# A change to a kernel

A Trainium2 kernel in raw Bass. Each change is traced through the code before it is run; then its result is given, and at the end why.

## The inputs

The reference program's inputs, by name, type and shape:

~~~text
L0_attn_x: float32 [8, 512, 256]
L0_attn_w_gate: float32 [256, 4]
L0_attn_w_q: float32 [256, 128]
L0_attn_w_k: float32 [4, 256, 128]
L0_attn_w_v: float32 [4, 256, 256]
L0_attn_w_gk1: float32 [4, 256, 16]
L0_attn_w_gk2: float32 [4, 16, 128]
L0_attn_b_gk: float32 [4, 128]
L0_attn_w_ks: float32 [256, 128]
L0_attn_w_vs: float32 [256, 256]
L0_attn_w_gk1s: float32 [256, 16]
L0_attn_w_gk2s: float32 [16, 128]
L0_attn_b_gks: float32 [128]
L0_attn_w_g: float32 [256, 256]
L0_attn_w_o: float32 [256, 256]
L0_attn_norm_w: float32 [64]
L0_ffn_Ws: float32 [256, 8]
L0_ffn_bs: float32 [8]
L0_ffn_W1: float32 [8, 256, 1024]
L0_ffn_b1: float32 [8, 1024]
L0_ffn_W2: float32 [8, 1024, 256]
L0_ffn_b2: float32 [8, 256]
~~~

## The kernel

This version passes the check below. Parts that the changes do not touch are left out, as marked.

~~~python
from contextlib import ExitStack
from itertools import product
import concourse.bass as bass
from concourse import mybir
F32 = mybir.dt.float32
BF16 = mybir.dt.bfloat16
I32 = mybir.dt.int32
ALU = mybir.AluOpType
ACT = mybir.ActivationFunctionType
AX = mybir.AxisListType
P = 128
B, S, D = 8, 512, 256
NT = B * S // P
TB = S // P
NH, HDK, HDV = 4, 32, 64
M, CAP = 4, 256
LOW = 16
NS = M + 1
SHARED = M
CH = 64
NCH = S // CH
NSH = B
NG = NSH + B * M * CAP // S
MROWS = M * CAP
GATED = 1360.0
E, F = 8, 1024
POOL_DIGITS = 12
NW = 4
KTOP = B * S // E
JT = KTOP // P
FT = F // P
GN = 16.0
EPS = 1e-5
ARENA = 16 * 1024
OUT_OF_RANGE = float(1 << 20)
def pieces(g):
    if g < NSH:
        return ((SHARED, 0, S),)
    m = 2 * ((g - NSH) % 2)
    return ((m, 0, CAP), (m + 1, CAP, S))
def half(c, h):
    at = c if h < 2 else 1 - c
    return slice(CH * at, CH * at + CH)
def routed(b):
    if b < B - 1:
        return range(max(b - 3, 0), b - 2)
    return range(b - 3 if b == B - 1 else b - 2, min(b - 1, B))
def build(nc, x, w_gate, w_q, w_k, w_v, w_gk1, w_gk2, b_gk, w_ks, w_vs, w_gk1s, w_gk2s, b_gks, w_g, w_o,
          norm_w, Ws, bs, W1, b1, W2, b2, out):
    xf = x.rearrange("b s d -> (b s) d")
    outf = out.rearrange("b s d -> (b s) d")
    x_c = [nc.dram_tensor(f"x_c{b}", (MROWS, D), F32, kind="Internal").ap() for b in range(B)]
    o_s = nc.dram_tensor("o_s", (B * S, D), F32, kind="Internal").ap()
    o_m = [nc.dram_tensor(f"o_m{b}", (MROWS, D), F32, kind="Internal").ap() for b in range(B)]
    x_p = nc.dram_tensor("x_p", (B * S, D + E), F32, kind="Internal").ap()
    with ExitStack() as ctx:
        def sb(name, shape, dt=F32):
            return ctx.enter_context(nc.sbuf_tensor(name, shape, dt))
        def sem(name):
            return ctx.enter_context(nc.semaphore(name))
        def sems(name, n):
            return [sem(f"{name}{i}") for i in range(n)]
        attn = ctx.enter_context(nc.psum_tensor("attn", [P, 4, 512], F32))
        flat = [ctx.enter_context(nc.psum_tensor(f"bank{i}", [P, 512], F32)) for i in range(4, 8)]
        bank = [attn[:, i, :] for i in range(4)] + [t[:, :] for t in flat]
        ident = sb("ident", [P, P])
        causal = sb("causal", [P, CH])
        rmask = sb("rmask", [P, S])
        after = sb("after", [P, P])
        ones = sb("ones", [P, P])
        same = sb("same", [P, P])
        below = sb("below", [P, P])
        tile_no = sb("tile_no", [P, NT * E], BF16)
        lane = sb("lane", [P, P], I32)
        zeros = sb("zeros", [P, 2048])
        ibuf = sb("ibuf", [P, B, TB, M], I32)
        lastrow = sb("lastrow", [P, B, TB, M])
        pidx = sb("pidx", [P, 1])
        ones_w = sb("ones_w", [P, NT * E])
        epst = sb("epst", [P, 1])
        wgg = sb("wgg", [P, 2, D + M])
        wo = sb("wo", [P, 2, D])
        nwb = sb("nwb", [P, D])
        wsb = sb("wsb", [P, 2, E])
        bsb = sb("bsb", [P, E])
        b1r = sb("b1r", [E * FT, P])
        b1c = sb("b1c", [P, E * FT])
        b2b = sb("b2b", [P, E, D])
        xT = sb("xT", [P, B, 2, S])
        big = sb("big", [P, NT * D])
# ... lines 91 to 109 left out
        arena_at = [0]
        def carve(shape, dt=F32, of=None):
            n = 1
            for d in shape[1:]:
                n *= d
            words = n * (2 if dt == BF16 else 4) // 4
            ap = arena[:, arena_at[0]:arena_at[0] + words]
            arena_at[0] += words
# ... lines 118 to 125 left out
        dv = lambda name, shape, dt=F32: carve(shape, dt)
# ... lines 127 to 160 left out
        hl = dv("hl", [P, TB * NH])
        hr = dv("hr", [P, TB * NH])
        on = dv("on", [P, TB, D])
        on2 = dv("on2", [P, TB, D])
# ... lines 165 to 199 left out
        idxc = sb("idxc", [P, 2, 16], I32)
        idxs = sb("idxs", [P, E, JT], I32)
        xT_flat = xT[:, :, :, :].rearrange("p b k s -> p (b k s)")
        gs_flat = gs[:, :, :].rearrange("p t d -> p (t d)")
        w_room = [at[:, 4096 * h:4096 * h + 4096] for at in (xT_flat, gs_flat) for h in range(2)]
        w1s = [r[:, 0:2 * F].rearrange("p (k f) -> p k f", k=2) for r in w_room]
        w2s = [r[:, 2 * F:2 * F + FT * D].rearrange("p (f d) -> p f d", f=FT) for r in w_room]
        ht = big[:, :].rearrange("p (r f t) -> p r f t", r=2, f=FT)
        arena_at[0] = 0
        xe = dv("xe", [P, 3, JT, D + E])
        xet = dv("xet", [P, 2, 2, KTOP])
        yb = dv("yb", [P, JT, D])
        ye = dv("ye", [P, 2, JT, D])
        c_step = sem("c_step")
        c_dve = sem("c_dve")
        wg_in = sem("wg_in")
        w_in = sem("w_in")
        wl_in = sem("wl_in"); w_tp = sem("w_tp"); w_t = sem("w_t"); w_mm = sem("w_mm"); w_z = sem("w_z")
        w_in2 = sem("w_in2")
        zero_st = sem("zero_st")
        x_in = sems("x_in", 4)
        a_st = sem("a_st"); a_mv = sem("a_mv"); a_lnv = sem("a_lnv"); a_rstd = sem("a_rstd")
        a_xn = sem("a_xn")
        a_tp = sem("a_tp"); a_xt = sem("a_xt"); a_g = sem("a_g"); a_eg = sem("a_eg")
        a_lg = sem("a_lg"); a_1 = sem("a_1"); a_2 = sem("a_2"); a_3 = sem("a_3"); a_gs = sem("a_gs")
        r_step = sem("r_step"); r_sub = sem("r_sub"); r_exp = sem("r_exp"); r_rout = sem("r_rout")
# ... lines 226 to 231 left out
        d_f = sem("d_f"); d_ek = sem("d_ek"); d_eq = sem("d_eq"); d_kd = sem("d_kd"); d_qd = sem("d_qd")
        d_kp = sem("d_kp"); d_kt = sem("d_kt"); d_s = sem("d_s"); d_am = sem("d_am"); d_vs = sem("d_vs")
        d_u = sem("d_u"); d_chain = sem("d_chain"); d_t = sem("d_t"); d_o = sem("d_o"); d_ob = sem("d_ob")
        d_st = sems("d_st", 2)
        x_re = sems("x_re", 2)
# ... lines 237 to 244 left out
        s_step = sem("s_step"); s_sub = sem("s_sub"); s_exp = sem("s_exp"); s_p8 = sem("s_p8"); p8_st = sem("p8_st")
        s_tp = sem("s_tp")
        s_bit = sem("s_bit"); s_cand2 = sem("s_cand2"); s_cmp = sem("s_cmp"); s_cnt = sem("s_cnt")
        s_four = sem("s_four"); s_add = sem("s_add"); s_cand = sem("s_cand"); s_base = sem("s_base")
        s_incl = sem("s_incl"); s_offs = sem("s_offs"); s_place = sem("s_place"); s_back = sem("s_back")
        s_digit = sem("s_digit"); s_oh = sem("s_oh"); s_idx = sem("s_idx"); s_idxc = sem("s_idxc")
        idx_in = sems("idx_in", E)
        b1_t = sem("b1_t"); b1_c = sem("b1_c")
        e_w = sems("e_w", NW); e_x = sems("e_x", 3)
        e_tp = sem("e_tp")
        e_xt = sem("e_xt")
        e_h = sem("e_h"); e_gl = sem("e_gl")
        e_y = sem("e_y"); e_yb = sem("e_yb"); e_ye = sem("e_ye")
        e_st = sem("e_st")
        block = ctx.enter_context(nc.Block())
        @block.gpsimd
        def _(pool):
            done = [0]
            def step(ins):
                done[0] += 1
                ins.then_inc(c_step, 1)
                pool.wait_ge(c_step, done[0])
            def select(ap, pattern, base, mult, op=ALU.is_ge, fill=0.0):
                step(nc.gpsimd.affine_select(out=ap, in_=ap, compare_op=op, fill=fill, base=base,
                                             pattern=pattern, channel_multiplier=mult))
            step(nc.gpsimd.memset(zeros[:, :], 0.0))
            step(nc.gpsimd.memset(ident[:, :], 0.0))
            select(ident[:, :], [[-1, P]], 0, 1, ALU.not_equal, 1.0)
            step(nc.gpsimd.memset(epst[:, :], EPS))
            step(nc.gpsimd.memset(ones[:, :], 1.0))
            step(nc.gpsimd.memset(ones_w[:, :], 1.0))
            step(nc.gpsimd.memset(after[:, :], 1.0))
            select(after[:, :], [[-1, P]], -1, 1)
            step(nc.gpsimd.iota(lane[:, :], pattern=[[-1, P]], base=P, channel_multiplier=1))
            step(nc.gpsimd.memset(causal[:, :], 1.0))
            for c in range(2):
                select(causal[CH * c:CH * c + CH, :], [[1, CH]], 0, -1)
            step(nc.gpsimd.memset(rmask[:, :], 1.0))
            step(nc.gpsimd.memset(rmask[:, :].rearrange("p (c t) -> p c t", c=NCH)[:, :, 0:1], 0.0))
            for h in range(2):
                step(nc.gpsimd.iota(ibuf[:, (B // 2) * h:(B // 2) * h + (B // 2), :, :],
                                    pattern=[[0, (B // 2)], [0, TB], [CAP, M]],
                                    base=CAP - 1, channel_multiplier=0))
            step(nc.gpsimd.tensor_copy(lastrow[:, :, :, :], ibuf[:, :, :, :]))
            ib = ibuf[:, :, :, :].rearrange("p a b c -> p (a b c)")
            step(nc.gpsimd.iota(ib[:, 32:33], pattern=[[0, 1]], base=0, channel_multiplier=1))
            step(nc.gpsimd.tensor_copy(pidx[:, :], ib[:, 32:33]))
            step(nc.gpsimd.iota(ib[:, :], pattern=[[0, E // 2], [1, 2], [2, NT // 2]], base=0,
                                channel_multiplier=0))
            for h in range(2):
                step(nc.gpsimd.tensor_copy(tile_no[:, P * h:P * h + P], ib[:, :]))
            for m in range(M):
                step(nc.gpsimd.memset(keyw[:, m:m + 1], float(M - m)))
            step(nc.gpsimd.memset(am[:, :, :, :], 0.0))
            assert done[0] == CONST_STEPS, done[0]
            pool.wait_ge(c_dve, 2)
            nc.gpsimd.tensor_copy(below[:, :], same[:, :]).then_inc(c_step, 1)
            pool.wait_ge(c_step, CONST_STEPS + 1)
            nc.gpsimd.affine_select(out=below[:, :], in_=below[:, :], compare_op=ALU.is_ge, fill=0.0, base=-1,
                                    pattern=[[1, P]], channel_multiplier=-1).then_inc(c_step, 1)
            pool.wait_ge(r_idx, 4)
            pool.wait_ge(zero_st, 16 * B)
            for b in range(B):
                for j in range(TB):
                    for k in range(2):
                        t = b * TB + j
                        nc.gpsimd.indirect_dma_start(
                            x_c[b], bass.IndirectOffsetOnAxis(sidx[:, k, t:t + 1], 0), xn[:, t, :], None,
                            bounds_check=MROWS - 1, oob_is_err=False).then_inc(scat[b // 2], 16)
            for q in range(B // 2):
                pool.wait_ge(scat[q], 16 * 4 * TB)
            for b in range(B):
                pool.wait_ge(d_st[0], 16 * (NSH // 2 + 1 + b))
                pool.wait_ge(d_st[1], 16 * (NSH // 2 + 1 + b))
                if b >= 4:
                    pool.wait_ge(f_oa, b - 3)
                for j in range(TB):
                    for k in range(2):
                        t = b * TB + j
                        nc.gpsimd.indirect_dma_start(
                            og[:, b % 4, k, j, :], None, o_m[b],
                            bass.IndirectOffsetOnAxis(gidx[:, k, t:t + 1], 0),
                            bounds_check=MROWS - 1, oob_is_err=False).then_inc(f_g[b % 4], 16)
            et = lambda a: a.rearrange("p (e t) -> p e t", e=E)
            pool.wait_ge(s_digit, 1)
            for c in range(POOL_DIGITS):
                ins = nc.gpsimd.tensor_scalar(oha[:, :, c, :], et(digit_bf[:, 0, :]), float(c), None, ALU.is_equal)
            ins.then_inc(s_oh, 1)
            pool.wait_ge(p8_st, 32)
            for r in range(2):
                pool.wait_ge(xp_st[r], 16 * B // 2)
                pool.wait_ge(out_st[r], 16 * B // 2)
            def gather(e):
                pool.wait_ge(idx_in[e], 16)
                if e >= 3:
                    pool.wait_ge(e_tp, 2 * (e - 2))
                    pool.wait_ge(e_ye, JT * (e - 2))
                for j in range(JT):
                    nc.gpsimd.indirect_dma_start(
                        xe[:, e % 3, j, :], None, x_p, bass.IndirectOffsetOnAxis(idxs[:, e, j:j + 1], 0),
                        bounds_check=B * S - 1, oob_is_err=False).then_inc(e_x[e % 3], 16)
            gather(0)
            gather(1)
            gather(2)
            for e in range(E):
                if e:
                    pool.wait_ge(e_st, 16 * JT * e)
                for j in range(JT):
                    pool.wait_ge(e_ye, JT * e + j + 1)
                    nc.gpsimd.indirect_dma_start(
                        outf, bass.IndirectOffsetOnAxis(idxs[:, e, j:j + 1], 0), ye[:, e % 2, j, :], None,
                        bounds_check=B * S - 1, oob_is_err=True, compute_op=ALU.add).then_inc(e_st, 16)
                if e + 3 < E:
                    gather(e + 3)
            pool.wait_ge(e_st, 16 * JT * E)
        @block.sync
        def _(sp):
            def load_x(b):
                if b >= 4:
                    sp.wait_ge(a_xn, TB * (b - 3))
                sp.dma_start(xa[:, b % 4, :, :],
                             xf[S * b:S * b + S, :].rearrange("(t p) d -> p t d", p=P)).then_inc(x_in[b % 4], 16)
            for b in range(4):
                load_x(b)
            kp = lambda w: w.rearrange("(k p) n -> p k n", p=P)
            sp.dma_start(wq[:, :, :], kp(w_q)).then_inc(w_in, 16)
            for m in range(NS):
                sp.dma_start(wk[:, m, :, :], kp(w_ks if m == SHARED else w_k[m])).then_inc(w_in, 16)
                sp.dma_start(wv[:, m, :, :], kp(w_vs if m == SHARED else w_v[m])).then_inc(w_in, 16)
            for b in range(4, B):
                load_x(b)
# ... lines 376 to 384 left out
            def load_group(g):
                n = g - NSH
                sp.wait_ge(scat[n // 4], 16 * 4 * TB)
                if n >= 2:
                    sp.wait_ge(d_xp, 2 * (n - 2) + 2)
                else:
                    sp.wait_ge(d_v, 2 * 2)
                rows = x_c[n // 2][S * (n % 2):S * (n % 2) + S, :]
                sp.dma_start(xin[:, n % 2, :, :], rows.rearrange("(t p) d -> p t d", p=P)).then_inc(d_in[n % 2], 16)
            def store_group(g):
                sp.wait_ge(d_ob, g + 1)
                n = g - NSH
                rows = o_s[S * g:S * g + S, :] if g < NSH else o_m[n // 2][S * (n % 2):S * (n % 2) + S, :]
                sp.dma_start(rows.rearrange("(t p) d -> p t d", p=P), ob[:, g % 2, :, :]).then_inc(d_st[g % 2], 16)
            for g in range(NG + 2):
                if g >= 2:
                    store_group(g - 2)
                if NSH <= g + 2 < NG:
                    load_group(g + 2)
            def load_osh(b):
                if b >= 3:
                    sp.wait_ge(f_oa, b - 2)
                sp.dma_start(osh[b % 3], o_s[S * b:S * b + S, :].rearrange("(t p) d -> p t d", p=P))\
                    .then_inc(f_sh[b % 3], 16)
            def load_xr(b):
                if b >= 2:
                    sp.wait_ge(f_x1, 2 * (b - 1))
                sp.dma_start(xr[:, b % 2, :, :], xf[S * b:S * b + S, :].rearrange("(t p) d -> p t d", p=P))\
                    .then_inc(x_re[b % 2], 16)
            for r in range(2):
                sp.wait_ge(d_st[r], 16 * (NG // 2))
            load_osh(0)
            load_osh(1)
# ... lines 418 to 433 left out
            def load_w(e):
                if e == 2:
                    sp.wait_ge(e_tp, 2)
                if e >= NW:
                    sp.wait_ge(e_y, JT * (e - NW + 1))
                sp.dma_start(w1s[e % NW], W1[e].rearrange("(k p) f -> p k f", p=P)).then_inc(e_w[e % NW], 16)
                sp.dma_start(w2s[e % NW], W2[e].rearrange("(f p) d -> p f d", p=P)).then_inc(e_w[e % NW], 16)
# ... lines 441 to 447 left out
            for e in range(E):
                sp.dma_start(idxs[:, e, :], idxc[32 * (e % 4):32 * (e % 4) + 32, e // 4, :]
                             .rearrange("p (l j) -> p l j", j=JT)).then_inc(idx_in[e], 16)
            for e in range(2, E):
                load_w(e)
        @block.scalar
        def _(act):
# ... lines 455 to 482 left out
            def a_copy(t, j):
                act.wait_ge(a_tp, t + 1)
                nc.scalar.activation(xT[:, t // TB, :, P * (t % TB):P * (t % TB) + P],
                                     bank[j % 2][:, 0:D].rearrange("p (k t) -> p k t", k=2),
                                     ACT.Copy).then_inc(a_xt, 1)
            def a_slot(b_std, b_tile):
# ... lines 489 to 493 left out
                if b_tile is not None:
                    for j in range(TB):
# ... lines 496 to 506 left out
                        nc.scalar.activation(eg2[:, j % 2, :], eg1[:, :], ACT.Exp, scale=-1.0).then_inc(a_2, 1)
            a_slot(0, None)
            a_copy(0, 0)
            for b in range(1, B):
                a_slot(b, b - 1)
            a_slot(None, B - 1)
            act.wait_ge(r_sub, 1)
            nc.scalar.activation(rt[1][:, :, :], rt[0][:, :, :], ACT.Exp).then_inc(r_exp, 1)
            def rows_in(g, k):
                n = g - NSH
                act.wait_ge(d_xp, 2 * n + k + 1)
                act.wait_ge(d_v, 2 * (g - 2) + 2)
                nc.scalar.activation(xt[:, n % 2, k, :], bank[4], ACT.Copy).then_inc(d_xt, 1)
            def values(g, h):
                act.wait_ge(d_v, 2 * g + h + 1)
                if g >= 2:
                    act.wait_ge(d_o, g - 1)
                nc.scalar.activation(vv[:, g % 2, 2 * h:2 * h + 2, :],
                                     bank[7].rearrange("p (j d) -> p j d", j=2), ACT.Copy).then_inc(d_vs, 1)
            for g in range(NG + 2):
                if g >= 2:
                    n = g - 2
                    act.wait_ge(d_o, n + 1)
                    if n >= 2:
                        act.wait_ge(d_st[n % 2], 16 * (n // 2))
                    rows = ob[:, n % 2, :, :].rearrange("p j (h v) -> p h j v", h=NH)
                    heads = attn[:, :, 0:TB * HDV].rearrange("p h (j v) -> p h j v", j=TB)
                    nc.scalar.activation(rows[:, 0:2, :, :], heads[:, 0:2, :, :], ACT.Copy)
                    for c in range(2):
                        ins = nc.scalar.activation(rows[CH * c:CH * c + CH, 2:4, :, :],
                                                   heads[half(c, 2), 2:4, :, :], ACT.Copy)
                    ins.then_inc(d_ob, 1)
                if 1 <= g <= NG:
                    n = g - 1
                    act.wait_ge(d_kp, n + 1)
                    if n >= 1:
                        act.wait_ge(d_u, n)
                    nc.scalar.activation(kt[:, :, :].rearrange("p (i j) c -> p i j c", i=2),
                                         attn[:, 2:4, 256:512].rearrange("p i (j c) -> p i j c", j=2),
                                         ACT.Copy).then_inc(d_kt, 1)
                if g < NG:
                    act.wait_ge(d_y, g + 1)
                    if g >= 1:
                        act.wait_ge(d_g, g)
                    nc.scalar.activation(zln[:, :], ybuf[:, :], ACT.Abs).then_inc(d_soft, 1)
                    act.wait_ge(d_soft, 3 * g + 1)
                    nc.scalar.activation(zln[:, :], zln[:, :], ACT.Exp, scale=-1.0).then_inc(d_soft, 1)
                    act.wait_ge(d_soft, 3 * g + 2)
                    nc.scalar.activation(zln[:, :], zln[:, :], ACT.Ln, bias=1.0).then_inc(d_soft, 1)
                    values(g, 0)
                    if NSH <= g + 1 < NG:
                        rows_in(g + 1, 0)
                    values(g, 1)
                    if NSH <= g + 1 < NG:
                        rows_in(g + 1, 1)
                    act.wait_ge(d_fd, g + 1)
                    if g >= 2:
                        act.wait_ge(d_t, g - 1)
                    nc.scalar.activation(fe[:, g % 2, 0:NCH - 1], fd[:, 0:NCH - 1], ACT.Exp, scale=1.0 / GN)\
                        .then_inc(d_f, 1)
                    act.wait_ge(d_hi, g + 1)
                    nc.scalar.activation(ek[:, :], ek[:, :], ACT.Exp, scale=-1.0 / GN).then_inc(d_ek, 1)
                    nc.scalar.activation(eq[:, :], eq[:, :], ACT.Exp, scale=1.0 / GN).then_inc(d_eq, 1)
            def squares(b):
                act.wait_ge(f_oa, b + 1)
                nc.scalar.activation(osq[:, :, :], oa[:, :, :], ACT.Square).then_inc(f_sq, 1)
            def head_rstd(b):
                act.wait_ge(f_hs, b + 1)
                nc.scalar.activation(hl[:, :], hs[:, :], ACT.Ln, bias=epst[:, 0:1], scale=1.0 / HDV)\
                    .then_inc(f_hl, 1)
                act.wait_ge(f_hl, b + 1)
                nc.scalar.activation(hr[:, :], hl[:, :], ACT.Exp, scale=-0.5).then_inc(f_hr, 1)
            def row_rstd(b):
                act.wait_ge(f_mv, b * TB + TB)
                nc.scalar.activation(lnv[:, :], mv[:, :, 1], ACT.Ln, bias=epst[:, 0:1]).then_inc(f_lnv, 1)
                act.wait_ge(f_lnv, b + 1)
                nc.scalar.activation(rstd[:, :], lnv[:, :], ACT.Exp, scale=-0.5).then_inc(f_rstd, 1)
            def norm2(b):
                act.wait_ge(f_shift, b + 1)
                if b >= 2:
                    act.wait_ge(xp_st[b % 2], 16 * (b // 2))
                    act.wait_ge(f_tp2, 2 * b - 2)
                for j in range(TB):
                    nc.scalar.activation(xn2[:, b % 2, j, :], x1[:, b % 2, j, :], ACT.Identity,
                                         bias=shift[:, j:j + 1], scale=rstd[:, j:j + 1]).then_inc(f_xn2, 1)
            def out_t(b):
                for k in range(2):
                    act.wait_ge(f_tp, 2 * b + k + 1)
                    nc.scalar.activation(ont[:, k, :], bank[k][:, :], ACT.Copy).then_inc(f_ont, 1)
            def norm_t(b):
                if b == 0:
                    for r in range(2):
                        act.wait_ge(d_st[r], 16 * (NG // 2))
                for k in range(2):
                    act.wait_ge(f_tp2, 2 * b + k + 1)
                    nc.scalar.activation(xn2t[:, k, :], bank[4 + k][:, :], ACT.Copy).then_inc(f_xt2, 1)
# ... lines 603 to 620 left out
            def rows_t(e, r):
                for k in range(2):
                    act.wait_ge(e_tp, 2 * e + k + 1)
                    nc.scalar.activation(xet[:, r, k, :], bank[k][:, :], ACT.Copy).then_inc(e_xt, 1)
            def e_slot(e, r, first, last, col):
                if not first:
                    act.wait_ge(e_y, JT * (e - 1))
                for f in range(FT):
                    act.wait_ge(e_h, FT * e + f + 1)
                    nc.scalar.activation(ht[:, r, f, :], bank[2 + f % 4][:, :], ACT.Gelu_apprx_tanh,
                                         bias=b1c[:, col(f)]).then_inc(e_gl, 1)
                    if f == 3 and not last:
                        rows_t(e + 1, 1 - r)
# ... lines 634 to 637 left out
        def _(dve):
            def norm_tiles(src, dst, b, st_sem, mv_sem, rs_sem, xn_sem):
                for j in range(TB):
                    nc.vector.bn_stats(st6[:, j, :], src(j)).then_inc(st_sem, 1)
                dve.wait_ge(st_sem, b * TB + TB)
                nc.vector.memset(held[:, :], 0.0)
                for j in range(TB):
                    nc.vector.bn_aggr(mv[:, j, :], st6[:, j, :]).then_inc(mv_sem, 1)
                dve.wait_ge(rs_sem, b + 1)
                for j in range(TB):
                    nc.vector.tensor_scalar(dst(j), src(j), mv[:, j, 0:1], rstd[:, j:j + 1],
                                            ALU.subtract, ALU.mult).then_inc(xn_sem, 1)
            def gate_tiles(b):
                for j in range(TB):
                    t = b * TB + j
                    pg = bank[2 + j % 2]
                    dve.wait_ge(a_2, t + 1)
                    nc.vector.tensor_copy(lg[:, t, :], pg[:, D:D + M]).then_inc(a_lg, 1)
                    if t >= 2:
                        dve.wait_ge(a_gs, t - 1)
                    nc.vector.tensor_tensor(eg3[:, j % 2, :], pg[:, 0:D], eg2[:, j % 2, :], ALU.mult).then_inc(a_3, 1)
                    dve.wait_ge(a_3, t + 1)
                    nc.vector.tensor_tensor(gs[:, t, :], eg3[:, j % 2, :], nwb[:, :], ALU.mult).then_inc(a_gs, 1)
            def norm_a(b):
                dve.wait_ge(x_in[b % 4], 16 * (b // 4 + 1))
                norm_tiles(lambda j: xa[:, b % 4, j, :], lambda j: xn[:, b * TB + j, :], b,
                           a_st, a_mv, a_rstd, a_xn)
# ... lines 665 to 670 left out
            dve.wait_ge(c_step, CONST_STEPS)
            nc.vector.tensor_scalar(lane[:, :], lane[:, :], E - 1, None, ALU.bitwise_and).then_inc(c_dve, 1)
            dve.wait_ge(c_dve, 1)
            nc.vector.tensor_scalar(same[:, :], lane[:, :], 0.0, None, ALU.is_equal).then_inc(c_dve, 1)
            done = [0]
            def step(ins):
                done[0] += 1
                ins.then_inc(r_step, 1)
                dve.wait_ge(r_step, done[0])
# ... lines 680 to 703 left out
            def room():
                dve.wait_ge(r_suf, 1)
                suf = bank[0][:, 0:NT * M].rearrange("p (t m) -> p t m", m=M)
                step(nc.vector.tensor_scalar(rt[0][:, :, :], suf, float(CAP - 1), None, ALU.is_le))
                lastr = lastrow[:, :, :, :].rearrange("p b j m -> p (b j) m")
                step(nc.vector.tensor_tensor(rt[1][:, :, :], lastr, suf, ALU.subtract))
                nc.vector.memset(held[:, :], 0.0).then_inc(r_read, 1)
# ... lines 711 to 723 left out
            def chained(ins):
                chain[0] += 1
                ins.then_inc(d_chain, 1)
                dve.wait_ge(d_chain, chain[0])
            per_chunk = lambda a: a.rearrange("p (c t) -> p c t", c=NCH)
            cum_c, eq_c, ek_c = per_chunk(cum[:, :]), per_chunk(eq[:, :]), per_chunk(ek[:, :])
            def gate_in(g):
                dve.wait_ge(d_z, g + 1)
                z = bank[4]
                if g < NSH:
                    ins = nc.vector.tensor_scalar(ybuf[:, :], z, bcol[:, SHARED:SHARED + 1], None, ALU.add)
                else:
                    m = pieces(g)[0][0]
                    ins = nc.vector.tensor_tensor(ybuf[:, :].rearrange("p (m t) -> p m t", m=2),
                                                  z.rearrange("p (m t) -> p m t", m=2),
                                                  bcol[:, m:m + 2].unsqueeze(2).to_broadcast([P, 2, CAP]), ALU.add)
                ins.then_inc(d_y, 1)
            def masked(g):
                dve.wait_ge(d_s, g + 1)
                if g >= 1:
                    dve.wait_ge(d_o, g)
                nc.vector.copy_predicated(
                    am[:, :, :, :],
                    causal[:, :].bitcast(I32).unsqueeze(1).unsqueeze(1).to_broadcast([P, NH, TB, CH]),
                    attn[:, :, 0:TB * CH].rearrange("p h (j t) -> p h j t", j=TB)).then_inc(d_am, 1)
            def gate_log(g):
                dve.wait_ge(d_soft, 3 * g + 3)
                nc.vector.scalar_tensor_tensor(ybuf[:, :], ybuf[:, :], 0.0, zln[:, :], ALU.min, ALU.subtract)\
                    .then_inc(d_g, 1)
            def states(g):
                dve.wait_ge(d_u, g + 1)
                dve.wait_ge(d_f, g + 1)
                heads = [lo // CH for _, lo, _ in pieces(g)]
                for c in range(NCH - 1):
                    u = bank[c % 2][:, 256 + CH * (c // 2):256 + CH * (c // 2) + CH]
                    if c + 1 in heads:
                        continue
                    if c in heads:
                        chained(nc.vector.tensor_copy(vst[:, c, :], u))
                    else:
                        chained(nc.vector.scalar_tensor_tensor(vst[:, c, :], vst[:, c - 1, :],
                                                               fe[:, g % 2, c - 1:c], u, ALU.mult, ALU.add))
                if g >= 1:
                    dve.wait_ge(d_o, g)
                nc.vector.tensor_tensor(tst[:, 1:NCH, :], vst[:, 0:NCH - 1, :],
                                        fe[:, g % 2, 0:NCH - 1].unsqueeze(2).to_broadcast([P, NCH - 1, HDV]),
                                        ALU.mult).then_inc(d_t, 1)
            def decay(g):
                dve.wait_ge(d_g, g + 1)
                nc.vector.tensor_tensor_scan(cum[:, :], rmask[:, :], ybuf[:, :], 0.0, ALU.mult, ALU.add)\
                    .then_inc(d_decay, 1)
                dve.wait_ge(d_decay, 3 * g + 1)
                mid = cum_c[:, :, CH // 2 - 1:CH // 2]
                nc.vector.tensor_tensor(eq_c, cum_c, mid.to_broadcast([P, NCH, CH]), ALU.subtract).then_inc(d_decay, 1)
                dve.wait_ge(d_decay, 3 * g + 2)
                if g >= 1:
                    dve.wait_ge(d_f, g)
                nc.vector.tensor_tensor(fd[:, 0:NCH - 1].unsqueeze(2), eq_c[:, 0:NCH - 1, CH - 1:CH],
                                        cum_c[:, 1:NCH, CH // 2 - 1:CH // 2], ALU.add).then_inc(d_fd, 1)
                nc.vector.tensor_scalar(eq_c[:, :, 0:CH // 2], eq_c[:, :, 0:CH // 2], GATED, None, ALU.min)\
                    .then_inc(d_decay, 1)
                dve.wait_ge(d_decay, 3 * g + 3)
                nc.vector.tensor_scalar(ek[:, :], eq[:, :], -GATED, None, ALU.max).then_inc(d_hi, 1)
            def decayed(g):
                dve.wait_ge(d_ek, g + 1)
                dve.wait_ge(d_k, g + 1)
                if g >= 1:
                    dve.wait_ge(d_s, g)
                nc.vector.tensor_tensor(kd[:, :], bank[5], ek[:, :], ALU.mult).then_inc(d_kd, 1)
                dve.wait_ge(d_eq, g + 1)
                dve.wait_ge(d_q, g + 1)
                if g >= 2:
                    dve.wait_ge(d_o, g - 1)
                nc.vector.scalar_tensor_tensor(qd[:, g % 2, :], bank[6], float(HDK) ** -0.5, eq[:, :],
                                               ALU.mult, ALU.mult).then_inc(d_qd, 1)
            for g in range(NG + 1):
                if g < NG:
                    gate_in(g)
                if g >= 1:
                    masked(g - 1)
                if g < NG:
                    gate_log(g)
                if g >= 1:
                    states(g - 1)
                if g < NG:
                    decay(g)
                if g == 0:
                    room()
                if g < NG:
                    decayed(g)
                if g < 2:
                    assign(g)
            def combine(b):
                dve.wait_ge(f_sh[b % 3], 16 * (b // 3 + 1))
                dve.wait_ge(f_g[b % 4], 16 * 2 * TB * (b // 4 + 1))
                if b:
                    dve.wait_ge(f_sq, b)
                    dve.wait_ge(f_on, b)
# ... lines 822 to 831 left out
            def head_squares(b):
                dve.wait_ge(f_sq, b + 1)
                nc.vector.tensor_reduce(hs[:, :], osq[:, :, :].rearrange("p j (h v) -> p (j h) v", h=NH),
                                        AX.X, ALU.add).then_inc(f_hs, 1)
            def gated(b):
                dve.wait_ge(f_hr, b + 1)
                nc.vector.tensor_tensor(on[:, :, :].rearrange("p j (h v) -> p (j h) v", h=NH),
                                        oa[:, :, :].rearrange("p j (h v) -> p (j h) v", h=NH),
                                        hr[:, :].unsqueeze(2).to_broadcast([P, TB * NH, HDV]), ALU.mult)\
                    .then_inc(f_on, 1)
                dve.wait_ge(f_on, b + 1)
                if b:
                    dve.wait_ge(f_tp, 2 * b)
                nc.vector.tensor_tensor(on2[:, :, :], on[:, :, :], gs[:, b * TB:b * TB + TB, :], ALU.mult)\
                    .then_inc(f_on2, 1)
            def residual(b):
                if b >= 2:
                    dve.wait_ge(out_st[b % 2], 16 * (b // 2))
                dve.wait_ge(x_re[b % 2], 16 * (b // 2 + 1))
                for q in range(2):
                    dve.wait_ge(f_y, 2 * b + q + 1)
                    nc.vector.tensor_tensor(x1[:, b % 2, 2 * q:2 * q + 2, :],
                                            bank[2 + q][:, :].rearrange("p (j d) -> p j d", j=2),
                                            xr[:, b % 2, 2 * q:2 * q + 2, :], ALU.add).then_inc(f_x1, 1)
            def row_stats(b):
                dve.wait_ge(f_x1, 2 * b + 2)
                if b:
                    dve.wait_ge(f_xn2, TB * b)
                for j in range(TB):
                    nc.vector.bn_stats(st6[:, j, :], x1[:, b % 2, j, :]).then_inc(f_st, 1)
                dve.wait_ge(f_st, b * TB + TB)
                for j in range(TB):
                    nc.vector.bn_aggr(mv[:, j, :], st6[:, j, :]).then_inc(f_mv, 1)
            def norm_shift(b):
                dve.wait_ge(f_rstd, b + 1)
                nc.vector.scalar_tensor_tensor(shift[:, :], mv[:, :, 0], -1.0, rstd[:, :], ALU.mult, ALU.mult)\
                    .then_inc(f_shift, 1)
            def router(b):
                dve.wait_ge(f_l, b + 1)
                nc.vector.tensor_tensor(l8[:, b * TB:b * TB + TB, :],
                                        bank[6 + b % 2][:, 0:TB * E].rearrange("p (j e) -> p j e", e=E),
                                        bsb[:, :].unsqueeze(1).to_broadcast([P, TB, E]), ALU.add).then_inc(f_l8, 1)
            dve.wait_ge(w_in2, 16 * 5)
            for b in range(B + 4):
# ... lines 876 to 890 left out
            def sstep(ins):
                done[0] += 1
                ins.then_inc(s_step, 1)
                dve.wait_ge(s_step, done[0])
# ... lines 895 to 945 left out
            thr = base[:, :].bitcast(F32)
            sstep(nc.vector.tensor_scalar(picked[:, 0, :], pt[:, :], thr, None, ALU.is_gt))
            sstep(nc.vector.tensor_scalar(picked[:, 1, :], pt[:, :], thr, None, ALU.is_equal))
            for k in range(2):
                nc.vector.tensor_tensor_scan(incl[:, k, :], ones_w[:, :], picked[:, k, :], 0.0, ALU.mult, ALU.add)\
# ... lines 951 to 963 left out
            sstep(nc.vector.tensor_scalar(et(posi[:, :]), bank[2][:, 0:NT * E].rearrange("p (t e) -> p e t", e=E),
                                          -1.0, None, ALU.add))
            sstep(nc.vector.tensor_scalar(digit[:, 0, :], posi[:, :], 4, None, ALU.arith_shift_right))
            sstep(nc.vector.tensor_scalar(digit[:, 1, :], posi[:, :], 15, None, ALU.bitwise_and))
            nc.vector.tensor_copy(digit_bf[:, :, :], digit[:, :, :]).then_inc(s_digit, 1)
            dve.wait_ge(s_digit, 1)
            for c in range(16):
                nc.vector.tensor_scalar(ohb[:, :, c, :], et(digit_bf[:, 1, :]), float(c), pidx[:, 0:1],
                                        ALU.is_equal, ALU.mult)
                nc.vector.scalar_tensor_tensor(ohb[:, :, 16 + c, :], et(digit_bf[:, 1, :]), float(c),
                                               et(tile_no[:, :]), ALU.is_equal, ALU.mult)
            for c in range(POOL_DIGITS, 32):
                ins = nc.vector.tensor_scalar(oha[:, :, c, :], et(digit_bf[:, 0, :]), float(c), None, ALU.is_equal)
            ins.then_inc(s_oh, 1)
            dve.wait_ge(s_idx, 1)
            sstep(nc.vector.tensor_copy(cidx[:, :, :], bank[3][:, 0:256].rearrange("p (g c) -> p g c", g=2)))
            for e in range(4):
                q = slice(32 * e, 32 * e + 32)
                nc.vector.scalar_tensor_tensor(idxc[q, :, :], cidx[q, :, 32 * e + 16:32 * e + 32], float(P),
                                               cidx[q, :, 32 * e:32 * e + 16], ALU.mult, ALU.add)\
                    .then_inc(s_idxc, 1)
            for e in range(E):
                r = e % 2
                if e:
                    dve.wait_ge(e_ye, JT * e)
                for j in range(JT):
                    n = JT * e + j
                    dve.wait_ge(e_y, n + 1)
                    nc.vector.tensor_tensor(yb[:, j, :], bank[6 + j % 2][:, 0:D], b2b[:, e, :], ALU.add)\
                        .then_inc(e_yb, 1)
                    dve.wait_ge(e_yb, n + 1)
                    if e >= 2 and j == 0:
                        dve.wait_ge(e_st, 16 * JT * (e - 1))
                    nc.vector.tensor_scalar(ye[:, r, j, :], yb[:, j, :], xe[:, e % 3, j, D + e:D + e + 1], None,
                                            ALU.mult).then_inc(e_ye, 1)
        @block.tensor
        def _(pe):
            pe.wait_ge(c_step, FIRST_STEPS)
            pe.wait_ge(wl_in, 16 * 9)
            for i in range(2 * NS):
                nc.tensor.transpose(bank[4 + i // 4][0:LOW, P * (i % 4):P * (i % 4) + P], w1r[:, i // 2, i % 2, :],
                                    ident[:, :])
            nc.tensor.transpose(bank[7][:, 0:NS], brow[0:NS, :], ident[0:NS, 0:NS]).then_inc(w_tp, 1)
            pe.wait_ge(w_t, 3)
            for i in range(2 * NS):
                ins = nc.tensor.matmul(bank[4 + i // 4][:, P * (i % 4):P * (i % 4) + P], w1t[0:LOW, i // 2, i % 2, :],
# ... lines 1010 to 1012 left out
            def a_transpose(t):
                pe.wait_ge(a_xn, t + 1)
                if t >= 2:
                    pe.wait_ge(a_xt, t - 1)
                for k in range(2):
                    ins = nc.tensor.transpose(bank[t % 2][:, P * k:P * k + P], xn[:, t, P * k:P * k + P],
                                              ident[:, :])
                ins.then_inc(a_tp, 1)
            def a_product(t):
                pe.wait_ge(a_xt, t + 1)
                if t >= 2:
                    pe.wait_ge(a_3, t - 1)
                for k in range(2):
                    ins = nc.tensor.matmul(bank[2 + t % 2][:, 0:D + M], xT[:, t // TB, k, P * (t % TB):P * (t % TB) + P], wgg[:, k, :],
                                           start=(k == 0), stop=(k == 1))
                ins.then_inc(a_g, 1)
# ... lines 1029 to 1036 left out
            def mm(out_, l, r, a=True, z=True):
                return nc.tensor.matmul(out_, l, r, start=a, stop=z, skip_group_check=True)
            def columns(g, k, lo, hi):
                return xT[:, g, k, lo:hi] if g < NSH else xt[:, (g - NSH) % 2, k, lo:hi]
            def channels(dst, w, g):
                for m, lo, hi in pieces(g):
                    for k in range(2):
                        ins = mm(dst[:, lo:hi], w(m)[:, k, :], columns(g, k, lo, hi), k == 0, k == 1)
                return ins
            def gate(g):
                if g >= NSH:
                    pe.wait_ge(d_xt, 2 * (g - NSH) + 2)
                if g >= 1:
                    pe.wait_ge(d_y, g)
                channels(bank[4], lambda m: wz[:, m, :, :], g).then_inc(d_z, 1)
            def keys(g):
                if g >= 1:
                    pe.wait_ge(d_kd, g)
                channels(bank[5], lambda m: wk[:, m, :, :], g).then_inc(d_k, 1)
            def queries(g):
                if g >= 1:
                    pe.wait_ge(d_qd, g)
                channels(bank[6], lambda m: wq[:, :, :], g).then_inc(d_q, 1)
            def values(g, h):
                if g or h:
                    pe.wait_ge(d_vs, 2 * g + h)
                for j in (2 * h, 2 * h + 1):
                    m = [p[0] for p in pieces(g) if p[1] <= P * j < p[2]][0]
                    for k in range(2):
                        ins = mm(bank[7][:, D * (j % 2):D * (j % 2) + D], columns(g, k, P * j, P * j + P),
                                 wv[:, m, k, :], k == 0, k == 1)
                ins.then_inc(d_v, 1)
            def rows_t(g, k):
                n = g - NSH
                if k == 0:
                    pe.wait_ge(d_in[n % 2], 16 * (n // 2 + 1))
                    pe.wait_ge(d_y, g)
                else:
                    pe.wait_ge(d_xt, 2 * n + 1)
                for j in range(TB):
                    ins = nc.tensor.transpose(bank[4][:, P * j:P * j + P], xin[:, n % 2, j, P * k:P * k + P],
                                              ident[:, :])
                ins.then_inc(d_xp, 1)
            def keys_t(g):
                pe.wait_ge(d_kd, g + 1)
                if g >= 1:
                    pe.wait_ge(d_ob, g)
                for j in range(TB):
                    ins = nc.tensor.transpose(bank[2 + j // 2][:, 256 + P * (j % 2):256 + P * (j % 2) + P],
                                              kd[:, P * j:P * j + P], ident[:, :])
                ins.then_inc(d_kp, 1)
            def scores(g):
                pe.wait_ge(d_qd, g + 1)
                pe.wait_ge(d_kt, g + 1)
                ranges = (range(TB), range(2), range(2), range(NH))
                if g % 2:
                    blocks = [(j, c, lo, h) for j, h, c, lo in product(*ranges[0:1], ranges[3], *ranges[1:3])]
                else:
                    blocks = [(j, c, lo, h) for lo, j, c, h in product(ranges[2], *ranges[0:2], ranges[3])]
                for j, c, lo, h in blocks:
                    lo = lo * CH // 2
                    s = slice(P * j + CH * c + lo, P * j + CH * c + lo + CH // 2)
                    t = slice(P * j + CH * c + lo, P * j + CH * c + CH)
                    to = slice(CH * c + lo, CH * c + lo + CH // 2)
                    r = slice(HDK * h, HDK * h + HDK)
                    ins = mm(bank[h][to, CH * j + lo:CH * j + CH], kd[r, s], qd[r, g % 2, t])
                ins.then_inc(d_s, 1)
            def updates(g):
                pe.wait_ge(d_am, g + 1)
                pe.wait_ge(d_vs, 2 * g + 2)
                ends = [hi // CH - 1 for _, _, hi in pieces(g)]
                for j in range(TB):
                    for h in range(NH):
                        for c in range(2):
                            if 2 * j + c in ends:
                                continue
                            s = slice(CH * c, CH * c + CH)
                            r = slice(HDK * h, HDK * h + HDK)
                            ins = mm(bank[c][r, 256 + CH * j:256 + CH * j + CH], kt[s, j, r],
                                     vv[s, g % 2, j, HDV * h:HDV * h + HDV])
                ins.then_inc(d_u, 1)
            def outputs(g):
                pe.wait_ge(d_t, g + 1)
                heads = [lo // CH for _, lo, _ in pieces(g)]
                opened = set()
                for j in range(TB):
                    for c in range(2):
                        n = 2 * j + c
                        if n in heads:
                            continue
                        t = slice(CH * n, CH * n + CH)
                        for h in range(NH):
                            r = slice(HDK * h, HDK * h + HDK)
                            mm(bank[h][half(c, h), HDV * j:HDV * j + HDV], qd[r, g % 2, t], tst[r, n, :],
                               (c, h) not in opened, False)
                            opened.add((c, h))
                for j in range(TB):
                    for i in range(2):
                        for c, h in ((0, i), (1, 3 - i), (1, 1 - i), (0, 2 + i)):
                            s = slice(CH * c, CH * c + CH)
                            ins = mm(bank[h][half(c, h), HDV * j:HDV * j + HDV], am[s, h, j, :],
                                     vv[s, g % 2, j, HDV * h:HDV * h + HDV], False, True)
                ins.then_inc(d_o, 1)
            def counts():
                pe.wait_ge(r_rout, 1)
                cnt = bank[0][:, 0:NT * M]
                rflat = rt[8][:, :, :].rearrange("p t m -> p (t m)")
                nc.tensor.matmul(cnt, after[:, :], rflat, start=True, stop=False, skip_group_check=True)
                r4 = rflat.rearrange("p (b j m) -> p b j m", b=B, m=M)
                c4 = cnt.rearrange("p (b j m) -> p b j m", b=B, m=M)
                for d in range(1, TB):
                    ins = nc.tensor.matmul(c4[:, :, 0:TB - d, :], ones[:, :], r4[:, :, d:TB, :], start=False,
                                           stop=(d == TB - 1), skip_group_check=True)
                ins.then_inc(r_suf, 1)
            for g in range(NG + 1):
                if g < NG:
                    gate(g)
                if g >= 1:
                    keys_t(g - 1)
                if g < NG:
                    keys(g)
                if g == 1:
                    pe.wait_ge(r_read, 1)
                if g >= 1:
                    scores(g - 1)
                if g < NG:
                    queries(g)
                lead = NSH <= g + 1 < NG
                if g >= 1 and not lead:
                    updates(g - 1)
                if g < NG:
                    values(g, 0)
                    if g == 0:
                        counts()
                    if lead:
                        updates(g - 1)
                        rows_t(g + 1, 0)
                    values(g, 1)
                    if lead:
                        rows_t(g + 1, 1)
                if g >= 1:
                    outputs(g - 1)
            pe.wait_ge(d_ob, NG)
            pe.wait_ge(w_in2, 16 * 5)
            def project(b):
                pe.wait_ge(f_on2, b + 1)
                for k in range(2):
                    if b:
# ... lines 1185 to 1246 left out
            def rows_t(e):
                pe.wait_ge(e_x[e % 3], 16 * JT * (e // 3 + 1))
                if e >= 1:
                    pe.wait_ge(e_xt, 2 * e)
                if e >= 2:
                    pe.wait_ge(e_h, FT * (e - 1))
                for k in range(2):
                    for j in range(JT):
                        ins = nc.tensor.transpose(bank[k][:, P * j:P * j + P], xe[:, e % 3, j, P * k:P * k + P],
                                                  ident[:, :])
                    ins.then_inc(e_tp, 1)
            def hidden(e, r):
                pe.wait_ge(e_w[e % NW], 32 * (e // NW + 1))
                pe.wait_ge(e_xt, 2 * e + 2)
                for f in range(FT):
                    if e or f >= 4:
                        pe.wait_ge(e_gl, FT * e + f - 3)
                    for k in range(2):
                        ins = mm(bank[2 + f % 4][:, :], w1s[e % NW][:, k, P * f:P * f + P], xet[:, r, k, :],
                                 k == 0, k == 1)
                    ins.then_inc(e_h, 1)
                    if f == 3 and e + 1 < E:
                        rows_t(e + 1)
            def output(e, r):
                pe.wait_ge(e_gl, FT * e + FT)
                for j in range(JT):
                    n = JT * e + j
                    if n >= 2:
                        pe.wait_ge(e_yb, n - 1)
                    for f in range(FT):
                        ins = mm(bank[6 + j % 2][:, 0:D], ht[:, r, f, P * j:P * j + P], w2s[e % NW][:, f, :],
                                 f == 0, f == FT - 1)
                    ins.then_inc(e_y, 1)
            rows_t(0)
            hidden(0, 0)
# ... lines 1282 to 1285 left out
CONST_STEPS = 27
FIRST_STEPS = 4
W_IN = 1 + 2 * NS
_INS = ['x', 'w_gate', 'w_q', 'w_k', 'w_v', 'w_gk1', 'w_gk2', 'b_gk', 'w_ks', 'w_vs', 'w_gk1s', 'w_gk2s', 'b_gks',
        'w_g', 'w_o', 'norm_w']
_INS = ['L0_attn_' + n for n in _INS] + ['L0_ffn_' + n for n in ['Ws', 'bs', 'W1', 'b1', 'W2', 'b2']]
_OUTS = [((B, S, D), 'float32')]
def kernel(**inputs):
# ... lines 1294 to 1299 left out
    for name in _INS:
        a = _np.ascontiguousarray(inputs[name])
        arrays[f"in_{name}_dram"] = a
        args.append(nc.dram_tensor(f"in_{name}_dram", a.shape, _mybir.dt.from_np(a.dtype), kind="ExternalInput").ap())
    for i, (shape, dtype) in enumerate(_OUTS):
        dt = _mybir.dt.from_np(_np.dtype(dtype))
        args.append(nc.dram_tensor(f"out_{i}_dram", shape, dt, kind="ExternalOutput").ap())
# ... lines 1307 to 1311 left out
~~~

## The check

Each version is built for the chip and then run in the instruction-level simulator with its race detector on. The run must end, and the outputs must be finite and agree with the reference within bounds. A version can fail by a data race, a semaphore race, a deadlock, NaN or inf, wrong values, a read of memory that it has not written, or a refusal by the build. The simulator fills memory that was never written with NaN and refuses most reads of bytes that still belong to an earlier tile.

## Change 1, to the kernel above

~~~diff
--- before.py
+++ after.py
@@ -553,12 +553,6 @@
                     nc.scalar.activation(zln[:, :], zln[:, :], ACT.Exp, scale=-1.0).then_inc(d_soft, 1)
                     act.wait_ge(d_soft, 3 * g + 2)
                     nc.scalar.activation(zln[:, :], zln[:, :], ACT.Ln, bias=1.0).then_inc(d_soft, 1)
-                    values(g, 0)
-                    if NSH <= g + 1 < NG:
-                        rows_in(g + 1, 0)
-                    values(g, 1)
-                    if NSH <= g + 1 < NG:
-                        rows_in(g + 1, 1)
                     act.wait_ge(d_fd, g + 1)
                     if g >= 2:
                         act.wait_ge(d_t, g - 1)
@@ -567,6 +561,12 @@
                     act.wait_ge(d_hi, g + 1)
                     nc.scalar.activation(ek[:, :], ek[:, :], ACT.Exp, scale=-1.0 / GN).then_inc(d_ek, 1)
                     nc.scalar.activation(eq[:, :], eq[:, :], ACT.Exp, scale=1.0 / GN).then_inc(d_eq, 1)
+                    values(g, 0)
+                    if NSH <= g + 1 < NG:
+                        rows_in(g + 1, 0)
+                    values(g, 1)
+                    if NSH <= g + 1 < NG:
+                        rows_in(g + 1, 1)
             def squares(b):
                 act.wait_ge(f_oa, b + 1)
                 nc.scalar.activation(osq[:, :, :], oa[:, :, :], ACT.Square).then_inc(f_sq, 1)
@@ -799,14 +799,11 @@
             for g in range(NG + 1):
                 if g < NG:
                     gate_in(g)
-                if g >= 1:
+                    gate_log(g)
+                    decay(g)
+                if g >= 1:
+                    states(g - 1)
                     masked(g - 1)
-                if g < NG:
-                    gate_log(g)
-                if g >= 1:
-                    states(g - 1)
-                if g < NG:
-                    decay(g)
                 if g == 0:
                     room()
                 if g < NG:
@@ -1080,20 +1077,16 @@
             def keys_t(g):
                 pe.wait_ge(d_kd, g + 1)
                 if g >= 1:
-                    pe.wait_ge(d_ob, g)
+                    pe.wait_ge(d_kt, g)
                 for j in range(TB):
                     ins = nc.tensor.transpose(bank[2 + j // 2][:, 256 + P * (j % 2):256 + P * (j % 2) + P],
                                               kd[:, P * j:P * j + P], ident[:, :])
                 ins.then_inc(d_kp, 1)
             def scores(g):
                 pe.wait_ge(d_qd, g + 1)
-                pe.wait_ge(d_kt, g + 1)
-                ranges = (range(TB), range(2), range(2), range(NH))
-                if g % 2:
-                    blocks = [(j, c, lo, h) for j, h, c, lo in product(*ranges[0:1], ranges[3], *ranges[1:3])]
-                else:
-                    blocks = [(j, c, lo, h) for lo, j, c, h in product(ranges[2], *ranges[0:2], ranges[3])]
-                for j, c, lo, h in blocks:
+                if g >= 1:
+                    pe.wait_ge(d_ob, g)
+                for j, h, c, lo in product(range(TB), range(NH), range(2), range(2)):
                     lo = lo * CH // 2
                     s = slice(P * j + CH * c + lo, P * j + CH * c + lo + CH // 2)
                     t = slice(P * j + CH * c + lo, P * j + CH * c + CH)
@@ -1102,7 +1095,9 @@
                     ins = mm(bank[h][to, CH * j + lo:CH * j + CH], kd[r, s], qd[r, g % 2, t])
                 ins.then_inc(d_s, 1)
             def updates(g):
-                pe.wait_ge(d_am, g + 1)
+                pe.wait_ge(d_kt, g + 1)
+                if g >= 1:
+                    pe.wait_ge(d_t, g)
                 pe.wait_ge(d_vs, 2 * g + 2)
                 ends = [hi // CH - 1 for _, _, hi in pieces(g)]
                 for j in range(TB):
@@ -1117,6 +1112,7 @@
                 ins.then_inc(d_u, 1)
             def outputs(g):
                 pe.wait_ge(d_t, g + 1)
+                pe.wait_ge(d_am, g + 1)
                 heads = [lo // CH for _, lo, _ in pieces(g)]
                 opened = set()
                 for j in range(TB):
@@ -1155,6 +1151,8 @@
                     keys_t(g - 1)
                 if g < NG:
                     keys(g)
+                if g >= 1:
+                    updates(g - 1)
                 if g == 1:
                     pe.wait_ge(r_read, 1)
                 if g >= 1:
@@ -1162,14 +1160,11 @@
                 if g < NG:
                     queries(g)
                 lead = NSH <= g + 1 < NG
-                if g >= 1 and not lead:
-                    updates(g - 1)
                 if g < NG:
                     values(g, 0)
                     if g == 0:
                         counts()
                     if lead:
-                        updates(g - 1)
                         rows_t(g + 1, 0)
                     values(g, 1)
                     if lead:
~~~

### Trace

1. The diff, hunk by hunk.
 - Scalar loop: `values(g, 0/1)` and `rows_in(g + 1, 0/1)` move behind the `fe`, `ek`, `eq` exponentials. They touch bank 7, bank 4, `vv`, `xt`, d_vs and d_xt.
 - Vector loop: the order becomes gate_in, gate_log, decay, then states(g-1), masked(g-1). It touches `ybuf`, `cum`, `eq`, `ek`, `fd`, `vst`, `tst`, `am` and banks 0-3.
 - `keys_t`: the wait on d_ob >= g becomes d_kt >= g. It writes banks 2,3, columns 256:512.
 - `scores`: the d_kt wait goes, d_ob >= g comes in, and one block order serves all g. It writes banks 0-3, columns 0:256.
 - `updates`: the d_am wait goes; d_kt >= g+1 and d_t >= g come in. It writes banks 0,1, columns 256:512.
 - `outputs`: gains d_am >= g+1.
 - Tensor loop: `updates(g - 1)` moves ahead of the r_read wait and of `scores(g - 1)`.

2. Could the new scalar order deadlock? At g=0, PE runs gate(0), keys(0), queries(0) and values(0,0) with no wait on d_vs. DVE reaches decay(0) after d_soft 3, and ACT reaches `ek`, `eq` through d_fd 1 and d_hi 1. ACT then meets `act.wait_ge(d_v, 1)`, already on its way. PE values(0,1) needs d_vs 1, which follows. `room()` needs r_suf from `counts()`, which stands before values(0,1). No cycle at g=0.

3. A middle trip, g=10.
 - PE: gate(10) needs d_xt 6 and d_y 10, both from trip 9. keys_t(9) needs d_kd 10 and d_kt 9. updates(9) needs d_kt 10, d_t 9, d_vs 20. scores(9) needs d_qd 10, d_ob 9. values(10,0) needs d_vs 20. rows_t(11,0) needs d_y 11; rows_t(11,1) needs d_xt 7. outputs(9) needs d_t 10, d_am 10.
 - ACT: ob(8) needs d_o 9, from trip 9. kt(9) needs d_kp 10 and d_u 9. The exponentials need d_fd 11, d_t 9, d_hi 11. Values and rows come last.
 - DVE: decay(10) needs d_f 10, from trip 9. states(9) needs d_u 10, d_f 10, d_o 9. masked(9) needs d_s 10. decayed(10) needs d_ek 11, d_k 11, d_s 10, d_q 11.
 Every value comes from an earlier trip or from another item of trip 10, and these waits form no cycle, so the trip completes.

4. Last trips. NG = 8 + 16 = 24 (8192/512 = 16). At g=24 PE runs keys_t(23), updates(23), scores(23), outputs(23). DVE runs states(23), masked(23). ACT g=24 gives ob(22) and kt(23), and g=25 gives ob(23), so d_ob reaches 24. The tail wait `pe.wait_ge(d_ob, NG)` is met.

5. Does updates(0) before `pe.wait_ge(r_read, 1)` hit the bank that `room()` reads? `counts()` fills bank 0 columns 0:128, and updates(0) writes bank 0 from column 256. updates(0) waits d_kt 1, which needs d_kp 1, which needs d_kd 1 from decayed(0). That follows `room()`, whose two reads of `suf` are `step`s that wait for r_step. The reads are complete first; scores(0) still follows r_read.

6. Do bytes in SBUF lose an order?
 - `eq`, `ek`: decay(g) rewrites them after decayed(g-1) read them on the same strict FIFO. decay(g) first waits d_g g+1, raised by a later vector instruction, so the readers are past. ACT's in-place writes were waited through d_ek and d_eq.
 - `fd`: d_f g guards it. `fe[g % 2]`: d_t g-1 covers states(g-2).
 - `am`: masked(g-1) waits d_o g-1. `tst`: the same wait in states. `kd`: decayed waits d_s g, behind both PE readers.
 - `kt`: ACT waits d_u n. `vv`: ACT waits d_o g-1; updates(g-1) waits d_vs 2g.
 - `xt`: rows_in(g+1) waits d_v 2g, so group g-1's last product has run.
 Nothing is lost in SBUF.

7. Do bytes in PSUM lose an order? keys_t(g-1) overwrites what kt(g-2) read: d_kt g-1 closes that. updates(g-1) overwrites what states(g-2) read: d_t g-1. scores(g-1) overwrites what ob(g-2) read: d_ob g-1. outputs(g-1) overwrites what masked(g-1) read: d_am g. By addresses alone, every pair is ordered. The single-matmul blocks carry start=True, and clearing bits leaves data in place, so `u` and `kd` transposes keep their values.

8. Is the single block order legal for even g? It is exactly the `g % 2` branch already used for odd groups. Each h keeps its own row strip and its own bank h, so two row tiles never share a bank. The outputs are unchanged.

9. Are banks kept apart, though? The Trainium skill's PSUM page says collisions go by bank × 32-partition quadrant, not by address: a TensorE write beside a VectorE or ScalarE access raises `PSUM_COLLISION`, disjoint columns included. First place: keys_t(g-1) writes bank 2 and 3, columns 256:512, all partitions. Its waits are d_kd g and d_kt g-1. Meanwhile ob(g-2) on ACT reads `heads`, banks 0-3 columns 0:256, after d_o g-1. Take g=2: keys_t(1) needs d_kd 2 and d_kt 1; ob(0) needs d_o 1, and d_o 1 is raised at the end of PE trip 1. PE then goes through gate(2) into keys_t(1). decayed(1) needs nothing from ob(0), so d_kd 2 does not imply d_ob 1. No chain orders the ACT read before the transposes; the removed d_ob wait was that chain.

10. Second place: after updates(g-1) raises d_u g, PE goes directly into scores(g-1), whose waits are d_qd g and d_ob g-1, both independent of states(g-1). DVE states(g-1) waits d_u g and then reads `bank[c % 2][:, 256 + ...]` for c=0..6, all partitions of banks 0 and 1. scores(g-1) writes bank 0 for h=0 and bank 1 for h=1, on all four quadrants. At g=1, states(0) makes seven chained reads while scores(0) issues 64 matmuls. Formerly updates followed d_am, and PE touched banks 0,1 next in outputs, behind d_t. Now nothing orders the two streams.

11. The remaining bank pairs. ob(g-2) against updates(g-1): updates waits d_kt g, an ACT increment behind the ob copies in strict FIFO, so it is closed. kt(g-1) against scores(g-1): updates stands between them and waits d_kt g. masked(g-1) against outputs(g-1): d_am g. ob(g-2) against states(g-1): d_u g comes through d_kt g. Banks 4 to 7 keep their waits.

12. Weighing. Deadlock, stale bytes and wrong addresses are all closed, and values would agree if banks were ignored. Two pairs share a bank and quadrants with no order: ob(g-2) with keys_t(g-1), and states(g-1) with scores(g-1). The second exists from g=1 on every schedule, and the long streams make overlap likely. The doubt is how strictly the detector treats disjoint columns of one bank. `assign` is left out and is not judged. The forecast is a PSUM bank conflict, met first between scores(0) and states(0).

Verdict before the run: it fails with a data race (chance of passing: 27 in 100).

### Result

The version failed with a data race.

~~~text
PsumBankConflict: PSUM bank conflict (core 0): DVE READ(attn) and the earlier PE WRITE(attn) both use PSUM bank 0, partitions 0-31, and nothing orders them: the earlier instruction is PE instruction #252 and engine DVE is only synchronized with PE instructions through #203.
Prior Instruction I-4926 :  PE Matmult out=[dt.float32@attn_set+192:[[2048, 32], [1, 64]]] in=[dt.float32@arena_set+8349:[[16384, 32], [1, 64]], dt.float32@arena_set+9373:[[16384, 32], [1, 32]]] start_tensor_calc=True stop_tensor_calc=True tile_size=(32, 32) tile_position=(0, 0) 
Current Instruction I-2889 : DVE TensorCopy wait:S[d_f]>=1 out=[dt.float32@arena_set+13085:[[16384, 128], [1, 64]]] in=[dt.float32@attn_set+256:[[2048, 128], [1, 64]]]  update:S[d_chain]++1
~~~

## Trying a fix

Step 10 found this: the DVE TensorCopy reading attn_set+256 is the c=0 copy in states(0); PE Matmult #252 at +192 is a scores(0) block with j=3, and DVE is synchronized only through #203. Step 9's pair, ob(g-2) with keys_t(g-1), needs mending too.

~~~diff
--- before.py
+++ after.py
@@ -1078,5 +1078,5 @@
                 pe.wait_ge(d_kd, g + 1)
                 if g >= 1:
-                    pe.wait_ge(d_kt, g)
+                    pe.wait_ge(d_ob, g)
                 for j in range(TB):
                     ins = nc.tensor.transpose(bank[2 + j // 2][:, 256 + P * (j % 2):256 + P * (j % 2) + P],
@@ -1085,4 +1085,5 @@
             def scores(g):
                 pe.wait_ge(d_qd, g + 1)
+                pe.wait_ge(d_t, g + 1)
                 if g >= 1:
                     pe.wait_ge(d_ob, g)
~~~

d_t g+1 follows every bank read in states(g), so scores(g) starts behind them. d_ob g puts keys_t(g) behind ob(g-1) and, by scalar order, kt(g-1). Neither wait closes a cycle: states(g) needs d_u g+1 from updates(g), now ahead of scores(g), and ob(g-1) needs d_o g from the previous tensor trip. The remaining risk is likely in the parts left out, such as assign, or in another bank pair the first report hid. Chance of passing: 88 in 100.

The patched version passed the check.

The patched version passed, which confirms the wait on d_t in `scores`; no run tested `pe.wait_ge(d_ob, g)` in `keys_t` alone, and no chip ran the version. The patch cures both faults. It gives up scores(g) beside states(g), banks 2 and 3 and the `tst` product included, and keys_t(g) beside ob(g-1). The forecast's remark on `assign` was a guess at left-out lines. The waits leave no further bank pair to mend at the printed places.

## Why change 1 failed

The deciding rule is in the Trainium skill's PSUM page: accesses are kept apart by bank and 32-partition quadrant, even at disjoint columns. Before the change, scores(g) ran ahead of updates(g), so states(g), behind d_u, followed both. The next TensorE write to banks 0 and 1 was outputs(g), behind d_t.

A chip could be harmed wherever the two streams overlap in time: that page gives status 1004 and mostly wrong data for colliding reads.

The trace in hindsight. Step 10 decided it. Its 64 matmuls and seven reads at g=1 recount correctly. One overstatement there: "for c=0..6" as a general range. Groups from NSH on have heads [0, 4], so c=3 is skipped and six columns are read. Nothing rests on it.

Step 12's doubt about how the detector treats disjoint columns is settled: they were refused.

Step 9's second fault holds by the code but was not reported, since the run stopped earlier. The patched version closes it.

Step 8 holds within scores(g). Steps 11 and 12 pass over a pair between two TensorE streams. In bank 1, updates(g) uses rows 64-127 of the array and scores(g) rows 32-63, on the same quadrants, and the change put scores(g) after updates(g) with no wait on d_u or d_t between. The same page gives the collision between row tiles for those of one tiling mode, and these two differ in it: 64 rows against 32. In the patched version the wait on d_t, which follows d_u, orders them as well.

The patched run reached its end with two waits added or changed, so it agrees with steps 2 to 4 without testing the failing version's own waits. `assign` was left out and was not used.

To carry over. When a change moves matmuls or swaps a wait between engines, list for each PSUM bank and quadrant the reads and writes of every engine, disjoint columns included, and find for each two accesses from different engines the semaphore that orders them, two reads included. Do the same for TensorE writes from different row tiles of one tiling mode.
